# Per-use columns for the vector engine's wait-carrying scratch tile in the gated cross-attention and LoRA-FFN block

A Trainium2 kernel in raw Bass, reviewed for correctness before it was run.

## The reference

~~~python
import numpy as np
import jax
import jax.numpy as jnp
def _softmax(x, axis=-1):
    return jax.nn.softmax(x, axis=axis)
def _gelu(x):
    return jax.nn.gelu(x, approximate=True)
def _silu(x):
    return jax.nn.silu(x)
def _sigmoid(x):
    return jax.nn.sigmoid(x)
def _layernorm(x, axis=-1, eps=1e-05):
    m = jnp.mean(x, axis=axis, keepdims=True)
    v = jnp.var(x, axis=axis, keepdims=True)
    return (x - m) / jnp.sqrt(v + eps)
def _scatter_add(tgt, idx, src, axis=0):
    return tgt.at[idx].add(src)
def _segment_sum(src, seg, n):
    return jax.ops.segment_sum(src, seg, n)
kernel_name = 'mk_flamingo_gated_d1_seqx_r4_f548e4'
def setup_inputs(seed: int=0):
    np.random.seed(seed)
    _w = jnp.asarray
    def _rec_inputs():
        import jax
        import jax.numpy as jnp
        _rk = jax.random.key(seed)
        x = -0.000125 + 0.9999 * jax.random.normal(jax.random.fold_in(_rk, 1), (8, 256, 1024), jnp.float32)
        _lenS = 256 - jax.random.randint(jax.random.fold_in(_rk, 7), (8,), 0, max(1, 256 // 4) + 1, jnp.int32)
        _lenS2 = 256 - jax.random.randint(jax.random.fold_in(_rk, 8), (8,), 0, max(1, 256 // 4) + 1, jnp.int32)
        _ctx_4096P = jax.random.normal(jax.random.fold_in(_rk, 11), (8, 16, 1024), jnp.float32)
        _ctx_4096c = jax.random.dirichlet(jax.random.fold_in(_rk, 511), 0.3 * jnp.ones((16,), jnp.float32), (8, 256))
        _ctx_4096t = jnp.einsum('bsk,bkd->bsd', _ctx_4096c, _ctx_4096P)
        _ctx_4096t = _ctx_4096t * jax.lax.rsqrt(jnp.mean(jnp.square(_ctx_4096t)) + 1e-12) * 0.953939
        ctx_4096 = -1.52775e-05 + 0.999936 * (_ctx_4096t + 0.3 * jax.random.normal(jax.random.fold_in(_rk, 611), (8, 256, 1024), jnp.float32))
        _g = jax.random.normal(jax.random.fold_in(_rk, 9001), (2, 1), jnp.float32)
        _g = jnp.sign(_g) * jnp.maximum(jnp.abs(_g), 1.0) + (_g == 0) * 1.0
        g_xattn = _g[0]
        g_ffn = _g[1]
        return (x, ctx_4096, g_xattn, g_ffn)
    x, ctx_4096, g_xattn, g_ffn = _rec_inputs()
    def _L0_xattn_setup():
        import jax, jax.numpy as jnp
        import numpy as np
        B, C, D = (8, 256, 1024)
        GROUPS = 8
        ATTN_SCALE = 1.0
        RESID = 1.0
        EPS = 1e-05
        key = jax.random.key(seed)
        ks = jax.random.split(key, 9)
        s = 1.0 / np.sqrt(C)
        return {'inp_q': jax.random.normal(ks[0], (B, C, D), jnp.float32), 'inp_k': jax.random.normal(ks[1], (B, C, D), jnp.float32), 'inp_v': jax.random.normal(ks[2], (B, C, D), jnp.float32), 'Wt': jax.random.normal(ks[3], (C, C), jnp.float32) * s, 'Wp': jax.random.normal(ks[4], (C, C), jnp.float32) * s, 'Wg': jax.random.normal(ks[5], (C, C), jnp.float32) * s, 'Wz': jax.random.normal(ks[6], (C, C // GROUPS), jnp.float32) * s, 'gn_w': jax.random.normal(ks[7], (C,), jnp.float32), 'gn_b': jax.random.normal(ks[8], (C,), jnp.float32)}
    _L0_xattn_all = _L0_xattn_setup()
    _L0_xattn_in = {k: v for k, v in _L0_xattn_all.items() if k in ('Wt', 'Wp', 'Wg', 'Wz', 'gn_w', 'gn_b')}
    del _L0_xattn_all
    def _L0_ffn_setup():
        import jax, jax.numpy as jnp
        import numpy as np
        D_IN = 1024
        D_OUT = 1024
        RANK = 16
        NUM_EXPERTS = 8
        TOP_K = 2
        SCALING = 32.0 / RANK
        key = jax.random.key(seed)
        ks = jax.random.split(key, 6)
        x = jax.random.normal(ks[0], (4, 512, D_IN), dtype=jnp.float32)
        W_base = jax.random.normal(ks[1], (D_OUT, D_IN), dtype=jnp.float32) * (1.0 / np.sqrt(D_IN))
        b_base = jax.random.normal(ks[2], (D_OUT,), dtype=jnp.float32) * 0.01
        W_router = jax.random.normal(ks[3], (NUM_EXPERTS, D_IN), dtype=jnp.float32) * 0.01
        A_stack = jax.random.uniform(ks[4], (NUM_EXPERTS, RANK, D_IN), dtype=jnp.float32, minval=-1.0, maxval=1.0) * (1.0 / np.sqrt(D_IN))
        B_stack = jax.random.normal(ks[5], (NUM_EXPERTS, D_OUT, RANK), dtype=jnp.float32) * 0.02
        return {'x': x, 'W_base': W_base, 'b_base': b_base, 'W_router': W_router, 'A_stack': A_stack, 'B_stack': B_stack}
    _L0_ffn_all = _L0_ffn_setup()
    _L0_ffn_in = {k: v for k, v in _L0_ffn_all.items() if k in ('W_base', 'b_base', 'W_router', 'A_stack', 'B_stack')}
    del _L0_ffn_all
    return {'x': x, 'ctx_4096': ctx_4096, 'g_xattn': g_xattn, 'g_ffn': g_ffn, 'L0_xattn_Wt': _L0_xattn_in['Wt'], 'L0_xattn_Wp': _L0_xattn_in['Wp'], 'L0_xattn_Wg': _L0_xattn_in['Wg'], 'L0_xattn_Wz': _L0_xattn_in['Wz'], 'L0_xattn_gn_w': _L0_xattn_in['gn_w'], 'L0_xattn_gn_b': _L0_xattn_in['gn_b'], 'L0_ffn_W_base': _L0_ffn_in['W_base'], 'L0_ffn_b_base': _L0_ffn_in['b_base'], 'L0_ffn_W_router': _L0_ffn_in['W_router'], 'L0_ffn_A_stack': _L0_ffn_in['A_stack'], 'L0_ffn_B_stack': _L0_ffn_in['B_stack']}
def reference(x, ctx_4096, g_xattn, g_ffn, L0_xattn_Wt, L0_xattn_Wp, L0_xattn_Wg, L0_xattn_Wz, L0_xattn_gn_w, L0_xattn_gn_b, L0_ffn_W_base, L0_ffn_b_base, L0_ffn_W_router, L0_ffn_A_stack, L0_ffn_B_stack):
    import jax
    import jax.numpy as jnp
    def _L0_xattn_ref(inp_q, inp_k, inp_v, Wt, Wp, Wg, Wz, gn_w, gn_b):
        import jax, jax.numpy as jnp
        import numpy as np
        B, C, D = (8, 256, 1024)
        GROUPS = 8
        ATTN_SCALE = 1.0
        RESID = 1.0
        EPS = 1e-05
        residual = inp_v * RESID
        t = jnp.einsum('oc,bcd->bod', Wt, inp_v)
        p = jnp.einsum('oc,bcd->bod', Wp, inp_q)
        g = jnp.einsum('oc,bcd->bod', Wg, inp_k)
        b, c, d = t.shape
        cg = c // GROUPS
        tg = t.reshape(b, GROUPS, cg * d)
        pg = p.reshape(b, GROUPS, cg * d)
        gg = g.reshape(b, GROUPS, cg * d)
        att = jnp.sum(pg * gg, axis=-1, keepdims=True) * ATTN_SCALE
        x = (att * tg).reshape(b, c, d)
        xg = x.reshape(b, GROUPS, cg, d)
        Wzg = Wz.reshape(GROUPS, cg, cg)
        y = jnp.einsum('goi,bgid->bgod', Wzg, xg).reshape(b, c, d)
        yg = y.reshape(b, GROUPS, cg * d)
        mu = jnp.mean(yg, axis=-1, keepdims=True)
        var = jnp.var(yg, axis=-1, keepdims=True)
        yn = ((yg - mu) * jax.lax.rsqrt(var + EPS)).reshape(b, c, d)
        return yn * gn_w[None, :, None] + gn_b[None, :, None] + residual
    def _L0_ffn_ref(x, W_base, b_base, W_router, A_stack, B_stack):
        import jax, jax.numpy as jnp
        import numpy as np
        D_IN = 1024
        D_OUT = 1024
        RANK = 16
        NUM_EXPERTS = 8
        TOP_K = 2
        SCALING = 32.0 / RANK
        orig_shape = x.shape
        xf = x.reshape(-1, D_IN)
        logits = xf @ W_router.T
        probs = jax.nn.softmax(logits, axis=-1)
        topk_p, topk_i = jax.lax.top_k(probs, TOP_K)
        topk_p = topk_p / jnp.sum(topk_p, axis=-1, keepdims=True)
        combine = jnp.sum(jax.nn.one_hot(topk_i, NUM_EXPERTS, dtype=xf.dtype) * topk_p[..., None], axis=1)
        h = jnp.einsum('nd,erd->ner', xf, A_stack)
        h = h * combine[..., None]
        lora_out = jnp.einsum('ner,eor->no', h, B_stack) * SCALING
        base_out = xf @ W_base.T + b_base
        out = base_out + lora_out
        return out.reshape(orig_shape[:-1] + (D_OUT,))
    x = x + jnp.tanh(g_xattn[0]) * _L0_xattn_ref(_layernorm(x, axis=-1), ctx_4096, ctx_4096, L0_xattn_Wt, L0_xattn_Wp, L0_xattn_Wg, L0_xattn_Wz, L0_xattn_gn_w, L0_xattn_gn_b)
    x = x + jnp.tanh(g_ffn[0]) * _L0_ffn_ref(_layernorm(x, axis=-1), L0_ffn_W_base, L0_ffn_b_base, L0_ffn_W_router, L0_ffn_A_stack, L0_ffn_B_stack)
    return x
_drawn_inputs = setup_inputs
def setup_inputs(seed=0):
    import zlib
    import numpy as np
    out = dict(_drawn_inputs(seed))
    spreads = {}
    factors = {'L0_ffn_b_base': 8.0}
    for name, (base, spread) in spreads.items():
        noise = np.random.default_rng([zlib.crc32(name.encode()), seed]).standard_normal(out[name].shape)
        drawn = base * np.exp(spread * noise) if base else spread * noise
        out[name] = jnp.asarray(drawn.astype(out[name].dtype))
    for name, factor in factors.items():
        out[name] = (out[name] * factor).astype(out[name].dtype)
    return out
~~~

## The kernel before

This version failed with a data race:

~~~text
RaceCondition: Single-core race (core 0)
WRITE(carrier) without proper synchronization with prior op WRITE(carrier) which is DVE instruction #54, but this WRITE is only synchronized with DVE instructions through #51.
Prior Instruction I-728 : DVE Memset wait:S[y_chain]>=1 out=[dt.float32@carrier_set:[[2, 128], [1, 2]]] mode=Const constant=0 
Current Instruction I-732 : DVE Memset wait:S[x_stats_done]>=3 out=[dt.float32@carrier_set:[[2, 128], [1, 2]]] mode=Const constant=0 
~~~

Parts that the change does not touch are left out, as marked.

~~~python
from contextlib import ExitStack
import concourse.bass as bass
from concourse import mybir
ALU = mybir.AluOpType
ACT = mybir.ActivationFunctionType
AX = mybir.AxisListType
F32 = mybir.dt.float32
F32R = mybir.dt.float32r
P = 128
EPS = 1e-5
TOP_K = 2
TINY = 1.2e-38
def gated_block_kernel(nc, x, ctx, g_both, wt, wp_t, wg_t, wz_t, gn_cols,
                       w_ext_t, b_base, b_stack_t, out):
    NB, C, D = x.shape
    T = C // P
    GROUPS, CG = wz_t.shape[0], wz_t.shape[1]
    NF = 512
    HALVES = D // NF
    PAIRS = T * HALVES
    KD = D // P
    WEXT = w_ext_t.shape[1]
    ER = b_stack_t.shape[0]
    E = WEXT - ER - D
    R = ER // E
    LORA_SCALE = 32.0 / R
    BASE = ER + E
    CHUNKS = [(0, BASE + 256), (BASE + 256, BASE + 640), (BASE + 640, WEXT)]
    NQ = 2 * T
    QB = KD // 2
    KH = KD // 2
    PIECES = 2 * len(CHUNKS) + 1
    PARTS = ((0, 0), (1, 0), (0, 1))
    assert T == 2 and HALVES == 2 and CG == 32 and ER == P and KD == 8
    x_v = x.rearrange("b (t p) d -> b p t d", p=P)
    ctx_v = ctx.rearrange("b (t p) d -> b p t d", p=P)
    out_v = out.rearrange("b (t p) d -> b p t d", p=P)
    with ExitStack() as stack:
        def sb(name, shape, dt=F32):
            return stack.enter_context(nc.sbuf_tensor(name, shape, dt))
        def sem(name):
            return stack.enter_context(nc.semaphore(name))
        def split(name, shape):
            return [sb(name + "_hi", shape, F32R), sb(name + "_lo", shape, F32R)]
        w_ext = split("w_ext", [P, KD, WEXT])
        b_up = split("b_up", [P, D])
        w_m = split("w_m", [P, T, C])
        w_p = split("w_p", [P, T, C])
        w_g = split("w_g", [P, T, C])
        tf_bias = sb("tf_bias", [P, D])
        x_raw = sb("x_raw", [P, T, D])
        ctx_raw = sb("ctx_raw", [P, T, D])
        xn = sb("xn", [P, D])
        g_sb = xn[:, :].rearrange("p (s n) -> p s n", s=2)
        xs = split("xs", [P, T, D])
        cs = split("cs", [P, T, D])
        w_sum = sb("w_sum", [P, T, D])
        y0 = sb("y0", [P, T, D])
        x1 = sb("x1", [P, T, D])
        xt = split("xt", [P, KD, C])
        late = sb("late", [P, max(T * D + D, 2 * KH * (BASE + 256))])
        resid = late[:, 0:T * D].rearrange("p (t d) -> p t d", t=T)
        fin = late[:, T * D:T * D + D]
        hc = sb("hc", [P, T, ER])
        hct = split("hct", [P, T, P])
        raw = x1[:, :, :].rearrange("p t d -> p (t d)")
        wt_raw = raw[:, 0:T * C].rearrange("p (t c) -> p t c", t=T)
        wz_raw = raw[:, T * C:T * C + T * CG].rearrange("p (t c) -> p t c", t=T)
        early_xn = [x1[:, t, :] for t in range(T)]
        WPLACE = KH * max(hi - lo for lo, hi in CHUNKS)
        place = [late[:, n * WPLACE:(n + 1) * WPLACE] for n in range(2)]
        wg_raw, wp_raw = [at[:, 0:T * C].rearrange("p (t c) -> p t c", t=T) for at in place]
        wz_diag = y0[:, 0, 0:T * P].rearrange("p (t c) -> p t c", t=T)
        ident = sb("ident", [P, P])
        group_ones = sb("group_ones", [P, P])
        tie = sb("tie", [P, E, E])
        minus_half = sb("minus_half", [P, T])
        gates = sb("gates", [P, 2])
        tg = sb("tg", [P, 2])
        gn_wb = sb("gn_wb", [P, 2, T])
        gn_tg = sb("gn_tg", [P, 2, T])
        carrier = sb("carrier", [P, 2])
        x_stats = sb("x_stats", [P, T, HALVES, 6])
        x_mv = sb("x_mv", [P, T, 2])
        x_var = sb("x_var", [P, T])
        x_rstd = sb("x_rstd", [P, T])
        y_stats = sb("y_stats", [P, T, HALVES, 6])
        row_sums = sb("row_sums", [P, T, 4])
        att = sb("att", [P, T])
        g_mean = sb("g_mean", [P, T])
        dev = sb("dev", [P, T])
        dev2 = sb("dev2", [P, T])
        row_var = sb("row_var", [P, T])
        att2 = sb("att2", [P, T])
        att_w = sb("att_w", [P, T])
        g_var = sb("g_var", [P, T])
        g_var_eps = sb("g_var_eps", [P, T])
        g_rstd = sb("g_rstd", [P, T])
        gn_scale = sb("gn_scale", [P, T])
        gn_drop = sb("gn_drop", [P, T])
        gn_shift = sb("gn_shift", [P, T])
        x1_stats = sb("x1_stats", [P, T, HALVES, 6])
        x1_mv = sb("x1_mv", [P, T, 2])
        x1_neg_mean = sb("x1_neg_mean", [P, T])
        x1_var = sb("x1_var", [P, T])
        x1_rstd = sb("x1_rstd", [P, T])
        fin_scale = sb("fin_scale", [P, T])
        fin_shift = sb("fin_shift", [P, T])
        logit = sb("logit", [P, T, E])
        neg_max = sb("neg_max", [P, T])
        prob = sb("prob", [P, T, E])
        diff = sb("diff", [P, T, E, E])
        beats = sb("beats", [P, T, E, E])
        rank = sb("rank", [P, T, E])
        top = sb("top", [P, T, E])
        top_sum = sb("top_sum", [P, T])
        top_inv = sb("top_inv", [P, T])
        combine = sb("combine", [P, T, E])
        bank = [stack.enter_context(nc.psum_tensor(f"bank{n}", [P, NF], F32)) for n in range(8)]
        tr_bank = [bank[0], bank[1]]
        first_bank = [bank[2], bank[3]]
        p_bank, g_bank = [bank[4], bank[6]], [bank[5], bank[7]]
        y_bank = [bank[4], bank[5], bank[6], bank[7]]
        rest_bank = [[bank[4], bank[5]], [bank[6], bank[7]]]
        small_loaded = sem("small_loaded")
        gn_loaded = sem("gn_loaded")
        wz_cleared = sem("wz_cleared")
        wz_placed = sem("wz_placed")
        wp_loaded = sem("wp_loaded")
        wg_loaded = sem("wg_loaded")
        wt_wz_loaded = sem("wt_wz_loaded")
        bias_loaded = sem("bias_loaded")
        piece_loaded = [sem(f"place{n}_loaded") for n in range(2)]
        piece_split = [sem(f"place{n}_split") for n in range(2)]
        tanh_done = sem("tanh_done")
        consts_ready = sem("consts_ready")
        consts_filled = sem("consts_filled")
        ident_zeroed = sem("ident_zeroed")
        ident_ready = sem("ident_ready")
        m_done = sem("m_done")
        wp_hi = sem("wp_hi")
        wg_hi = sem("wg_hi")
        wp_ready = sem("wp_ready")
        wg_ready = sem("wg_ready")
        wm_hi = sem("wm_hi")
        wm_ready = sem("wm_ready")
        piece_hi = sem("piece_hi")
        gn_tg_ready = sem("gn_tg_ready")
        tf_bias_ready = sem("tf_bias_ready")
        x_loaded = [sem(f"x{t}_loaded") for t in range(T)]
        ctx_loaded = [sem(f"ctx{t}_loaded") for t in range(T)]
        x_var_ready = sem("x_var_ready")
        x_rstd_ready = sem("x_rstd_ready")
        xn_ready = sem("xn_ready")
        x_hi_ready = sem("x_hi_ready")
        x_lo_ready = sem("x_lo_ready")
        c_hi_ready = sem("c_hi_ready")
        c_lo_ready = sem("c_lo_ready")
        w_sum_ready = sem("w_sum_ready")
        p_done = sem("p_done")
        g_done = sem("g_done")
        g_copied = sem("g_copied")
        att_part = sem("att_part")
        y_done = sem("y_done")
        y_copied = sem("y_copied")
        means_ready = sem("means_ready")
        means_summed = sem("means_summed")
        vars_ready = sem("vars_ready")
        vars_summed = sem("vars_summed")
        g_var_ready = sem("g_var_ready")
        g_rstd_ready = sem("g_rstd_ready")
        x1_ready = sem("x1_ready")
        x1_var_ready = sem("x1_var_ready")
        x1_rstd_ready = sem("x1_rstd_ready")
        x1c_ready = sem("x1c_ready")
        resid_ready = sem("resid_ready")
        xt_done = sem("xt_done")
        xt_hi_ready = sem("xt_hi_ready")
        xt_lo_ready = sem("xt_lo_ready")
        first_done = sem("first_done")
        fin_scalars_ready = sem("fin_scalars_ready")
        gate_in_ready = sem("gate_in_ready")
        exp_done = sem("exp_done")
        hc_ready = sem("hc_ready")
        hct_done = sem("hct_done")
        hct_hi_ready = sem("hct_hi_ready")
        hct_lo_ready = sem("hct_lo_ready")
        ffn_done = sem("ffn_done")
        banks_read = sem("banks_read")
        added = sem("added")
        stored = sem("stored")
        CREDIT = 2 * T
        tail_done = sem("tail_done")
        tail_scaled = sem("tail_scaled")
        tail_added = sem("tail_added")
        x_stats_done = sem("x_stats_done")
        x_mv_done = sem("x_mv_done")
        y_chain = sem("y_chain")
        gn_chain = sem("gn_chain")
        x1_chain = sem("x1_chain")
        gate_chain = sem("gate_chain")
        def opening(b):
            return isinstance(b, int) and b == 0
        def count(per_batch, b, k):
            return per_batch * b + k
        def credited(per_batch, b, k):
            return 1 + count(per_batch, b, k)
        def banks_read_by(b, t):
            return CREDIT + T * b + t + 1
        def piece_parts(n):
            if n == PIECES - 1:
                return [w[:, :] for w in b_up]
            (lo, hi), k = CHUNKS[n // 2], n % 2 * KH
            return [w[:, k:k + KH, lo:hi] for w in w_ext]
        def piece_raw(n):
            if n == PIECES - 1:
                return place[n % 2][:, 0:D]
            lo, hi = CHUNKS[n // 2]
            return place[n % 2][:, 0:KH * (hi - lo)].rearrange("p (k n) -> p k n", k=KH)
        block = stack.enter_context(nc.Block())
        @block.sync
        def _(sp):
            def load_ctx(b, t):
                sp.dma_start(ctx_raw[:, t, :], ctx_v[b][:, t, :]).then_inc(ctx_loaded[t], 16)
            def load_x(b, t):
                sp.dma_start(x_raw[:, t, :], x_v[b][:, t, :]).then_inc(x_loaded[t], 16)
            def load(b):
# ... lines 228 to 386 left out
                act.wait_ge(g_done, count(PAIRS, b, n + 1))
                if n >= 2 or not opening(b):
                    act.wait_ge(att_part, count(PAIRS, b, n - 1))
                nc.scalar.activation(g_sb[:, n % 2, :], g_bank[n % 2][:, :], ACT.Copy).then_inc(g_copied, 1)
            def y_copy(b, n):
                act.wait_ge(y_done, count(PAIRS, b, n + 1))
                m, h = n // HALVES, n % HALVES
                nc.scalar.activation(y0[:, m, h * NF:(h + 1) * NF], y_bank[n][:, :], ACT.Copy)\
                    .then_inc(y_copied, 1)
            def x1_center(b, t):
                act.wait_ge(x1_var_ready, count(T, b, t + 1))
                nc.scalar.activation(y0[:, t, :], x1[:, t, :], ACT.Identity, bias=x1_neg_mean[:, t:t + 1])\
                    .then_inc(x1c_ready, 1)
            def xt_high(b, q):
                t, h = q // 2, q % 2
                act.wait_ge(xt_done, count(NQ, b, q + 1))
                nc.scalar.activation(xt[0][:, h * QB:(h + 1) * QB, t * P:(t + 1) * P],
                                     tr_bank[q % 2][:, :].rearrange("p (k n) -> p k n", k=QB), ACT.Copy)\
                    .then_inc(xt_hi_ready, 1)
            def exps(b, t):
                act.wait_ge(gate_in_ready, count(T, b, t + 1))
                nc.scalar.activation(prob[:, t, :], logit[:, t, :], ACT.Exp, bias=neg_max[:, t:t + 1])\
                    .then_inc(exp_done, 1)
            def hct_high(b, t):
                act.wait_ge(hct_done, count(T, b, t + 1))
                nc.scalar.activation(hct[0][:, t, :], tr_bank[1][:, 0:P], ACT.Copy).then_inc(hct_hi_ready, 1)
            def finish(b, t):
                act.wait_ge(fin_scalars_ready, count(1, b, 1))
                act.wait_ge(stored, credited(16 * T, b, 16 * t))
                act.wait_ge(ffn_done, count(T, b, t + 1))
                banks = [first_bank[t][:, BASE:CHUNKS[0][1]]]
                banks += [rest_bank[t][n][:, 0:CHUNKS[n + 1][1] - CHUNKS[n + 1][0]] for n in range(2)]
                for (lo, hi), src in zip(CHUNKS, banks):
                    last = nc.scalar.activation(fin[:, max(lo - BASE, 0):hi - BASE], src, ACT.Identity,
                                                bias=fin_shift[:, t:t + 1], scale=fin_scale[:, t:t + 1])
                last.then_inc(banks_read, 1)
            def finish_last():
                t = T - 1
                act.wait_ge(stored, credited(16 * T, NB - 1, 16 * t))
                for n, (lo, hi) in enumerate(CHUNKS):
                    src = first_bank[t][:, BASE:hi] if n == 0 else rest_bank[t][n - 1][:, 0:hi - lo]
                    if n < len(CHUNKS) - 1:
                        act.wait_ge(tail_done, n + 1)
                    else:
                        act.wait_ge(ffn_done, T * NB)
                    nc.scalar.activation(fin[:, max(lo - BASE, 0):hi - BASE], src, ACT.Identity,
                                         bias=fin_shift[:, t:t + 1], scale=fin_scale[:, t:t + 1])\
                        .then_inc(tail_scaled, 1)
            act.sem_inc(banks_read, CREDIT)
            for free in (hct_lo_ready, added, stored):
                act.sem_inc(free, 1)
            act.dma_start(wt_raw, wt.rearrange("(t p) c -> p t c", p=P)).then_inc(wt_wz_loaded, 16)
            act.dma_start(wz_raw, wz_t.rearrange("(t q) i o -> (q i) t o", t=T)).then_inc(wt_wz_loaded, 16)
            act.dma_start(gates[:, :], g_both.partition_broadcast(P)).then_inc(small_loaded, 16)
            def piece_high(n):
                act.wait_ge(piece_loaded[n % 2], 16 * (n // 2 + 1))
                nc.scalar.activation(piece_parts(n)[0], piece_raw(n), ACT.Copy).then_inc(piece_hi, 1)
            ctx_high(0, 0)
            act.wait_ge(wg_loaded, 16)
            nc.scalar.activation(w_g[0][:, :, :], wg_raw, ACT.Copy).then_inc(wg_hi, 1)
            act.wait_ge(m_done, 1)
            nc.scalar.activation(w_m[0][:, :, :], bank[0][:, :].rearrange("p (t c) -> p t c", t=T), ACT.Copy)\
                .then_inc(wm_hi, 1)
            ctx_high(0, 1)
            act.wait_ge(small_loaded, 16)
            nc.scalar.activation(tg[:, :], gates[:, :], ACT.Tanh).then_inc(tanh_done, 1)
            g_copy(0, 0)
            act.wait_ge(wp_loaded, 16)
            nc.scalar.activation(w_p[0][:, :, :], wp_raw, ACT.Copy).then_inc(wp_hi, 1)
            x_high(0, 0, early_xn[0])
            g_copy(0, 1)
            y_copy(0, 0)
            y_copy(0, 1)
            y_copy(0, 2)
            x_high(0, 1, early_xn[1])
            y_copy(0, 3)
            act.wait_ge(g_done, PAIRS)
            ctx_high(1, 0)
            ctx_high(1, 1)
            g_copy(0, 2)
            g_copy(0, 3)
            x_high(1, 0, early_xn[0])
            piece_high(0)
            x_high(1, 1, early_xn[1])
            g_copy(1, 0)
            g_copy(1, 1)
            piece_high(1)
            x1_center(0, 0)
            xt_high(0, 0)
            xt_high(0, 1)
            x1_center(0, 1)
            def step(i, prepare, first=False):
                for n in range(PAIRS):
                    if not (first and n < 2):
                        g_copy(i, n)
                    if n == 2 or n == 1 and not first:
                        xt_high(i - 1, 2 * n - 2)
                        xt_high(i - 1, 2 * n - 1)
                    if first and n in (1, 2):
                        piece_high(n + 1)
                for n in range(PAIRS):
                    y_copy(i, n)
                    if first and n % 2:
                        piece_high(4 + n // 2)
                    if n == 1 and prepare:
                        x_high(i + 1, 0, xn[:, :])
                if first:
                    x_high(i + 1, 1, xn[:, :])
                if prepare:
                    ctx_high(i + 1, 0)
                    ctx_high(i + 1, 1)
                    if not first:
                        x_high(i + 1, 1, xn[:, :])
                exps(i - 1, 0)
                if first:
                    piece_high(6)
                exps(i - 1, 1)
                hct_high(i - 1, 0)
                x1_center(i, 0)
                finish(i - 1, 0)
                x1_center(i, 1)
                hct_high(i - 1, 1)
                finish(i - 1, 1)
            step(1, True, first=True)
            with act.Fori(2, NB - 1) as i:
                step(i, True)
            step(NB - 1, False)
            for q in range(NQ):
                xt_high(NB - 1, q)
            exps(NB - 1, 0)
            exps(NB - 1, 1)
            hct_high(NB - 1, 0)
            finish(NB - 1, 0)
            hct_high(NB - 1, 1)
            finish_last()
        @block.vector
        def _(dve):
            xn_whole = xn[:, :]
            def x_stat(b, t):
                dve.wait_ge(x_loaded[t], count(16, b, 16))
                for h in range(HALVES):
                    last = nc.vector.bn_stats(x_stats[:, t, h, :], x_raw[:, t, h * NF:(h + 1) * NF])
                last.then_inc(x_stats_done, 1)
            def x_scalars(b, t):
                dve.wait_ge(x_stats_done, count(T, b, t + 1))
                nc.vector.memset(carrier[:, :], 0.0)
                nc.vector.bn_aggr(x_mv[:, t, :], x_stats[:, t, :, :]).then_inc(x_mv_done, 1)
                dve.wait_ge(x_mv_done, count(T, b, t + 1))
                nc.vector.tensor_scalar(x_var[:, t:t + 1], x_mv[:, t, 1:2], EPS, None, ALU.add)\
                    .then_inc(x_var_ready, 1)
            def x_norm(b, t, normed):
                dve.wait_ge(x_rstd_ready, count(T, b, t + 1))
                if t == 0 and normed is xn_whole:
                    dve.wait_ge(att_part, count(PAIRS, b, 0))
                nc.vector.tensor_scalar(normed, x_raw[:, t, :], x_mv[:, t, 0:1], x_rstd[:, t:t + 1],
                                        ALU.subtract, ALU.mult).then_inc(xn_ready, 1)
            def x_low(b, t, normed):
                dve.wait_ge(x_hi_ready, count(T, b, t + 1))
                nc.vector.tensor_tensor(xs[1][:, t, :], normed, xs[0][:, t, :].bitcast(F32), ALU.subtract)\
                    .then_inc(x_lo_ready, 1)
            def sum_inputs(b, tiles=range(T)):
                for t in tiles:
                    dve.wait_ge(ctx_loaded[t], count(16, b, 16))
                    dve.wait_ge(x_loaded[t], count(16, b, 16))
                    nc.vector.scalar_tensor_tensor(w_sum[:, t, :], ctx_raw[:, t, :], tg[:, 0:1], x_raw[:, t, :],
                                                   ALU.mult, ALU.add).then_inc(w_sum_ready, 1)
            def att_sum(b, n):
                m, h = n // HALVES, n % HALVES
                dve.wait_ge(p_done, count(PAIRS, b, n + 1))
                dve.wait_ge(g_copied, count(PAIRS, b, n + 1))
                g = g_sb[:, n % 2, :]
                nc.vector.tensor_tensor_reduce(g, p_bank[n % 2][:, :], g, 1.0, 0.0, ALU.mult, ALU.add,
                                               row_sums[:, m, h:h + 1]).then_inc(att_part, 1)
            def y_stat(b, n):
                m, h = n // HALVES, n % HALVES
                dve.wait_ge(y_copied, count(PAIRS, b, n + 1))
                last = nc.vector.bn_stats(y_stats[:, m, h, :], y0[:, m, h * NF:(h + 1) * NF])
                if n == PAIRS - 1:
                    last.then_inc(y_chain, 1)
            def y_means(b):
                dve.wait_ge(y_chain, count(1, b, 1))
                nc.vector.memset(carrier[:, :], 0.0)
                for m in range(T):
                    last = nc.vector.bn_aggr(row_sums[:, m, 2:4], y_stats[:, m, :, :])
                last.then_inc(means_ready, 1)
            def group_means(b):
                def link(ins, k):
                    ins.then_inc(gn_chain, 1)
                    dve.wait_ge(gn_chain, count(6, b, k))
                sums = bank[0][:, 0:3 * T].rearrange("p (t k) -> p t k", t=T)
                dve.wait_ge(means_summed, count(1, b, 1))
                nc.vector.tensor_reduce(att[:, :], sums[:, :, 0:2], AX.X, ALU.add)
                link(nc.vector.tensor_scalar(g_mean[:, :], sums[:, :, 2], 1.0 / CG, None, ALU.mult), 1)
                nc.vector.tensor_tensor(att2[:, :], att[:, :], att[:, :], ALU.mult)
                link(nc.vector.tensor_tensor(dev[:, :], row_sums[:, :, 2], g_mean[:, :], ALU.subtract), 2)
                nc.vector.tensor_tensor(att_w[:, :], att[:, :], gn_tg[:, 0, :], ALU.mult)
                link(nc.vector.tensor_tensor(dev2[:, :], dev[:, :], dev[:, :], ALU.mult), 3)
                nc.vector.tensor_tensor(row_var[:, :], dev2[:, :], row_sums[:, :, 3], ALU.add)\
                    .then_inc(vars_ready, 1)
            def group_var(b):
                def link(ins, k):
                    ins.then_inc(gn_chain, 1)
                    dve.wait_ge(gn_chain, count(6, b, k))
                dve.wait_ge(vars_summed, count(1, b, 1))
                link(nc.vector.scalar_tensor_tensor(g_var[:, :], bank[0][:, 0:T], 1.0 / CG, att2[:, :],
                                                    ALU.mult, ALU.mult), 4)
                nc.vector.tensor_scalar(g_var_eps[:, :], g_var[:, :], EPS, None, ALU.add)\
                    .then_inc(g_var_ready, 1)
            def group_scalars(b):
                def link(ins, k):
                    ins.then_inc(gn_chain, 1)
                    dve.wait_ge(gn_chain, count(6, b, k))
                dve.wait_ge(g_rstd_ready, count(1, b, 1))
                link(nc.vector.tensor_tensor(gn_scale[:, :], att_w[:, :], g_rstd[:, :], ALU.mult), 5)
                link(nc.vector.tensor_tensor(gn_drop[:, :], gn_scale[:, :], g_mean[:, :], ALU.mult), 6)
                nc.vector.tensor_tensor(gn_shift[:, :], gn_tg[:, 1, :], gn_drop[:, :], ALU.subtract)
            def x1_sum(b, t):
                if t == 0:
                    dve.wait_ge(w_sum_ready, count(T, b, T))
                    if not opening(b):
                        dve.wait_ge(x1c_ready, count(T, b, 0))
                        dve.wait_ge(resid_ready, count(T, b, 0))
                nc.vector.scalar_tensor_tensor(x1[:, t, :], y0[:, t, :], gn_scale[:, t:t + 1],
                                               w_sum[:, t, :], ALU.mult, ALU.add).then_inc(x1_ready, 1)
            def x1_stat(b, t):
                dve.wait_ge(x1_ready, count(T, b, t + 1))
                for h in range(HALVES):
                    last = nc.vector.bn_stats(x1_stats[:, t, h, :], x1[:, t, h * NF:(h + 1) * NF])
                last.then_inc(x1_chain, 1)
                dve.wait_ge(x1_chain, count(2 * T, b, 2 * t + 1))
                nc.vector.memset(carrier[:, :], 0.0)
                nc.vector.bn_aggr(x1_mv[:, t, :], x1_stats[:, t, :, :]).then_inc(x1_chain, 1)
                dve.wait_ge(x1_chain, count(2 * T, b, 2 * t + 2))
                nc.vector.tensor_scalar(x1_neg_mean[:, t:t + 1], x1_mv[:, t, 0:1], -1.0, None, ALU.mult)
                nc.vector.tensor_scalar(x1_var[:, t:t + 1], x1_mv[:, t, 1:2], EPS, None, ALU.add)\
                    .then_inc(x1_var_ready, 1)
            def xt_low(b, q):
                t, h = q // 2, q % 2
                at = (slice(None), slice(h * QB, (h + 1) * QB), slice(t * P, (t + 1) * P))
                dve.wait_ge(xt_hi_ready, count(NQ, b, q + 1))
                nc.vector.tensor_tensor(xt[1][at], tr_bank[q % 2][:, :].rearrange("p (k n) -> p k n", k=QB),
                                        xt[0][at].bitcast(F32), ALU.subtract).then_inc(xt_lo_ready, 1)
            def fin_scalars(b):
                dve.wait_ge(x1_rstd_ready, count(1, b, 1))
                dve.wait_ge(banks_read, banks_read_by(b - 1, T - 1))
                nc.vector.tensor_scalar(fin_scale[:, :], x1_rstd[:, :], tg[:, 1:2], None, ALU.mult)
                nc.vector.tensor_copy(fin_shift[:, :], gn_shift[:, :]).then_inc(fin_scalars_ready, 1)
            def gate(b, t):
                def link(ins, k):
                    ins.then_inc(gate_chain, 1)
                    dve.wait_ge(gate_chain, count(7 * T, b, 7 * t + k))
                dve.wait_ge(first_done, count(T, b, t + 1))
                link(nc.vector.tensor_scalar(logit[:, t, :], first_bank[t][:, ER:BASE], x1_rstd[:, t:t + 1],
                                             None, ALU.mult), 1)
                nc.vector.tensor_reduce(neg_max[:, t:t + 1], logit[:, t, :], AX.X, ALU.max, negate=True)\
                    .then_inc(gate_in_ready, 1)
                link(nc.vector.tensor_tensor(diff[:, t, :, :],
                                             logit[:, t, :].unsqueeze(1).broadcast_to((P, E, E)),
                                             logit[:, t, :].unsqueeze(2).broadcast_to((P, E, E)),
                                             ALU.subtract), 2)
                link(nc.vector.tensor_tensor(beats[:, t, :, :], diff[:, t, :, :], tie[:, :, :], ALU.is_ge), 3)
                link(nc.vector.tensor_reduce(rank[:, t, :], beats[:, t, :, :], AX.X, ALU.add), 4)
                dve.wait_ge(exp_done, count(T, b, t + 1))
                link(nc.vector.scalar_tensor_tensor(top[:, t, :], rank[:, t, :], TOP_K - 0.5, prob[:, t, :],
                                                    ALU.is_lt, ALU.mult, accum_out=top_sum[:, t:t + 1]), 5)
                link(nc.vector.reciprocal(top_inv[:, t:t + 1], top_sum[:, t:t + 1]), 6)
                link(nc.vector.tensor_scalar(combine[:, t, :], top[:, t, :], top_inv[:, t:t + 1], LORA_SCALE,
                                             ALU.mult, ALU.mult), 7)
                nc.vector.tensor_tensor(hc[:, t, :].rearrange("p (e r) -> p e r", e=E),
                                        first_bank[t][:, 0:ER].rearrange("p (e r) -> p e r", e=E),
                                        combine[:, t, :].unsqueeze(2).broadcast_to((P, E, R)),
                                        ALU.mult).then_inc(hc_ready, 1)
            def hct_low(b, t):
                dve.wait_ge(hct_hi_ready, count(T, b, t + 1))
                nc.vector.tensor_tensor(hct[1][:, t, :], tr_bank[1][:, 0:P], hct[0][:, t, :].bitcast(F32),
                                        ALU.subtract).then_inc(hct_lo_ready, 1)
            nc.vector.memset(wz_diag[:, :, :], 0.0).then_inc(wz_cleared, 1)
            nc.vector.memset(group_ones[:, :], 0.0)
            nc.vector.memset(tie[:, :, :], TINY).then_inc(consts_filled, 1)
            nc.vector.memset(minus_half[:, :], -0.5).then_inc(consts_ready, 1)
            dve.wait_ge(consts_filled, 1)
            for q in range(P // CG):
                nc.vector.memset(group_ones[q * CG:(q + 1) * CG, q * CG:(q + 1) * CG], 1.0)
            for e in range(1, E):
                nc.vector.memset(tie[:, e, 0:e], 0.0)
            def ctx_low(b, t):
                dve.wait_ge(c_hi_ready, count(T, b, t + 1))
                nc.vector.tensor_tensor(cs[1][:, t, :], ctx_raw[:, t, :], cs[0][:, t, :].bitcast(F32),
                                        ALU.subtract).then_inc(c_lo_ready, 1)
            def piece_low(n):
                dve.wait_ge(piece_hi, n + 1)
                hi, lo = piece_parts(n)
                nc.vector.tensor_tensor(lo, piece_raw(n), hi.bitcast(F32), ALU.subtract)\
                    .then_inc(piece_split[n % 2], 1)
            dve.wait_ge(wt_wz_loaded, 32)
            dve.wait_ge(wz_cleared, 1)
            for q in range(P // CG):
                rows = slice(q * CG, (q + 1) * CG)
                last = nc.vector.tensor_copy(wz_diag[rows, :, rows], wz_raw[rows, :, :])
            last.then_inc(wz_placed, 1)
            ctx_low(0, 0)
            dve.wait_ge(wm_hi, 1)
            nc.vector.tensor_tensor(w_m[1][:, :, :], bank[0][:, :].rearrange("p (t c) -> p t c", t=T),
                                    w_m[0][:, :, :].bitcast(F32), ALU.subtract).then_inc(wm_ready, 1)
            ctx_low(0, 1)
            dve.wait_ge(tanh_done, 1)
            for t in range(T):
                x_stat(0, t)
                x_scalars(0, t)
                sum_inputs(0, [t])
                x_norm(0, t, early_xn[t])
            x_low(0, 0, early_xn[0])
            x_low(0, 1, early_xn[1])
            dve.wait_ge(gn_loaded, 16)
            nc.vector.tensor_scalar(gn_tg[:, :, :], gn_wb[:, :, :], tg[:, 0:1], None, ALU.mult)\
                .then_inc(gn_tg_ready, 1)
            y_stat(0, 0)
            y_stat(0, 1)
            att_sum(0, 0)
            y_stat(0, 2)
            att_sum(0, 1)
            y_stat(0, 3)
            att_sum(0, 2)
            x_stat(1, 0)
            att_sum(0, 3)
            y_means(0)
            x_scalars(1, 0)
            x_stat(1, 1)
            dve.wait_ge(x_lo_ready, count(T, 1, 0))
            x_norm(1, 0, early_xn[0])
            group_means(0)
            x_scalars(1, 1)
            x_norm(1, 1, early_xn[1])
            group_var(0)
            group_scalars(0)
            dve.wait_ge(x_lo_ready, count(T, 1, T))
            x1_sum(0, 0)
            x1_stat(0, 0)
            att_sum(1, 0)
            x1_sum(0, 1)
            x1_stat(0, 1)
            att_sum(1, 1)
            xt_low(0, 0)
            xt_low(0, 1)
            sum_inputs(1)
            dve.wait_ge(bias_loaded, 16)
            nc.vector.tensor_scalar(tf_bias[:, :], tf_bias[:, :], tg[:, 1:2], None, ALU.mult)\
                .then_inc(tf_bias_ready, 1)
            def step(i, prepare, first=False):
                for n in range(PAIRS):
                    if not (first and n < 2):
                        att_sum(i, n)
                    if n == 2 or n == 1 and not first:
                        xt_low(i - 1, 2 * n - 2)
                        xt_low(i - 1, 2 * n - 1)
                        if prepare and not first:
                            x_stat(i + 1, n - 1)
                    if first and n == 1:
                        piece_low(2)
                if first:
                    x_stat(i + 1, 0)
                    x_stat(i + 1, 1)
                if prepare:
                    for t in range(T):
                        x_scalars(i + 1, t)
                    x_norm(i + 1, 0, xn_whole)
                for n in range(PAIRS):
                    y_stat(i, n)
                y_means(i)
                if prepare:
                    x_low(i + 1, 0, xn_whole)
                    dve.wait_ge(x_lo_ready, count(T, i + 1, 1))
                    x_norm(i + 1, 1, xn_whole)
                if first:
                    piece_low(4)
                fin_scalars(i - 1)
# ... lines 763 to 955 left out
_OUT_SHAPE = (8, 256, 1024)
def kernel(x, ctx_4096, g_xattn, g_ffn, L0_xattn_Wt, L0_xattn_Wp, L0_xattn_Wg, L0_xattn_Wz, L0_xattn_gn_w,
# ... lines 958 to 976 left out
    for name, a in arrays.items():
        a = np.ascontiguousarray(a)
        feeds[f"in_{name}"] = a
        args.append(nc.dram_tensor(f"in_{name}", a.shape, mybir.dt.from_np(a.dtype), kind="ExternalInput").ap())
    out = nc.dram_tensor("out", _OUT_SHAPE, F32, kind="ExternalOutput").ap()
# ... lines 982 to 985 left out
~~~

## The change

The vector engine places a tiny memset in front of each `bn_aggr`, so that the memset holds the semaphore wait and the aggregate follows it in queue order. All of these memsets used to write one shared two-column tile. The change widens `carrier` to `2 * T + 1` columns and gives each kind of use its own: one per tile for the input statistics, one per tile for the `x1` statistics, and one for the group-norm means. Memsets from different chains then no longer touch the same bytes, and no new waits are needed.

~~~diff
--- before.py
+++ after.py
@@ -78,9 +78,9 @@
         gates = sb("gates", [P, 2])
         tg = sb("tg", [P, 2])
         gn_wb = sb("gn_wb", [P, 2, T])
         gn_tg = sb("gn_tg", [P, 2, T])
-        carrier = sb("carrier", [P, 2])
+        carrier = sb("carrier", [P, 2 * T + 1])
         x_stats = sb("x_stats", [P, T, HALVES, 6])
         x_mv = sb("x_mv", [P, T, 2])
         x_var = sb("x_var", [P, T])
         x_rstd = sb("x_rstd", [P, T])
@@ -528,9 +528,9 @@
                     last = nc.vector.bn_stats(x_stats[:, t, h, :], x_raw[:, t, h * NF:(h + 1) * NF])
                 last.then_inc(x_stats_done, 1)
             def x_scalars(b, t):
                 dve.wait_ge(x_stats_done, count(T, b, t + 1))
-                nc.vector.memset(carrier[:, :], 0.0)
+                nc.vector.memset(carrier[:, t:t + 1], 0.0)
                 nc.vector.bn_aggr(x_mv[:, t, :], x_stats[:, t, :, :]).then_inc(x_mv_done, 1)
                 dve.wait_ge(x_mv_done, count(T, b, t + 1))
                 nc.vector.tensor_scalar(x_var[:, t:t + 1], x_mv[:, t, 1:2], EPS, None, ALU.add)\
                     .then_inc(x_var_ready, 1)
@@ -564,9 +564,9 @@
                 if n == PAIRS - 1:
                     last.then_inc(y_chain, 1)
             def y_means(b):
                 dve.wait_ge(y_chain, count(1, b, 1))
-                nc.vector.memset(carrier[:, :], 0.0)
+                nc.vector.memset(carrier[:, 2 * T:2 * T + 1], 0.0)
                 for m in range(T):
                     last = nc.vector.bn_aggr(row_sums[:, m, 2:4], y_stats[:, m, :, :])
                 last.then_inc(means_ready, 1)
             def group_means(b):
@@ -613,9 +613,9 @@
                 for h in range(HALVES):
                     last = nc.vector.bn_stats(x1_stats[:, t, h, :], x1[:, t, h * NF:(h + 1) * NF])
                 last.then_inc(x1_chain, 1)
                 dve.wait_ge(x1_chain, count(2 * T, b, 2 * t + 1))
-                nc.vector.memset(carrier[:, :], 0.0)
+                nc.vector.memset(carrier[:, T + t:T + t + 1], 0.0)
                 nc.vector.bn_aggr(x1_mv[:, t, :], x1_stats[:, t, :, :]).then_inc(x1_chain, 1)
                 dve.wait_ge(x1_chain, count(2 * T, b, 2 * t + 2))
                 nc.vector.tensor_scalar(x1_neg_mean[:, t:t + 1], x1_mv[:, t, 0:1], -1.0, None, ALU.mult)
                 nc.vector.tensor_scalar(x1_var[:, t:t + 1], x1_mv[:, t, 1:2], EPS, None, ALU.add)\
~~~

## The check

The check is the build for the chip, then a run in the instruction-level simulator with its race detector on. The run must end, and the outputs must be finite and agree with the reference within bounds. The ways it can end:

A. it passes
B. a data race: two accesses to the same memory (SBUF, PSUM or DRAM) that nothing orders, a PSUM bank conflict among them
C. a semaphore race: a wait that different increments can meet, or an increment or clear that is not ordered with a wait and can change what the wait sees
D. deadlock or hang: instructions wait on each other for ever, whether the build finds the cycle, the simulator stops, or the run times out
E. NaN or inf turns up in an output or on the way
F. wrong values: finite, but they differ from the reference by more than the check allows
G. a read of memory that was never written or still holds another tile's data, or an access out of bounds
H. the build refuses the kernel: no space, an operand or instruction that the hardware rules do not allow, or a check of the builder such as low-precision accumulation
I. the chip stops the program with an error

## The review, before the run

**Carrier layout.** With `T == 2` the tile is `[P, 5]`. `x_scalars` writes `carrier[:, t:t + 1]` (columns 0 and 1). `x1_stat` writes `carrier[:, T + t:T + t + 1]` (columns 2 and 3). `y_means` writes `carrier[:, 2 * T:2 * T + 1]` (column 4). The ranges are disjoint and in bounds. The visible code never reads the tile, so only write-after-write matters.

**The reported pair.** In the opening, `y_means(0)` is followed directly by `x_scalars(1, 0)`. The latter's wait `x_stats_done >= 3` reaches only the second `bn_stats` of `x_stat(1, 0)`, issued before the `y_means` memset. The two memsets now write columns 4 and 0, so they no longer conflict.

**Each column against its own previous write.** The Trainium skill's "VectorE: DVE Perf Modes" says queue order alone does not make a same-engine read-after-write safe, and the printed report flags a same-engine write-after-write, so each reuse needs a wait or an explicit drain.
- Columns 0 and 1: the `bn_aggr` after the memset does `.then_inc(x_mv_done, 1)`, and `dve.wait_ge(x_mv_done, count(T, b, t + 1))` follows at once. That covers the memset before the next batch reuses the column.
- Columns 2 and 3: `x1_chain` does the same. Its counts are 1, 2, 3, 4 in batch 0 and 5 to 8 in batch 1, matching `count(2 * T, b, 2 * t + 1)` and `2 * t + 2`.
- Column 4: the last `bn_aggr` increments `means_ready`. `group_means` waits on `means_summed`, whose sums use those means, and then on `gn_chain` links from later DVE instructions. All this precedes `y_means(b + 1)`.

**Granularity of the checker.** The fix needs columns 4 and 0 of the one tile to count as separate. `att_sum(0, 0)` and `att_sum(0, 1)` write `row_sums[:, 0, 0:1]` and `[:, 0, 1:2]` with no visible DVE self-wait between them. The earlier run got past both, which supports tracking by access pattern.

**Does the memset still protect the aggregate?** The wait stays on the memset, and `bn_aggr` is behind it in the same queue. `x_scalars(0, 0)`, `x_scalars(0, 1)` and `y_means(0)` precede the second memset of the reported pair and use this form without complaint.

**DVE stream after the old failure point.**
- `group_means(0)`: `att` is read after link 1, `g_mean` after link 1, `dev` after link 2 and `dev2` after link 3. This is ordered.
- `group_var` and `group_scalars`: `att2` is covered by link 2, `att_w` by link 3 and `gn_drop` by link 6. The `gn_chain` total is 6 per batch, matching `count(6, b, k)`.
- `x1_sum(0, 0)` overwrites `early_xn[0]`, after `dve.wait_ge(x_lo_ready, count(T, 1, T))` = 4. The two `x_low(1, t)` increments are not in the visible DVE code, so another engine must supply them. The change does not touch this.
- `x_norm(2, 0, xn_whole)` overwrites the `g_sb` bytes, after `att_part` reaches 8.
- `x_norm(i + 1, 1, xn_whole)` follows `x_low(i + 1, 0)` and its `x_lo_ready` wait, so `xn` is free.
- `x1_neg_mean` is rewritten after the `x1c_ready` wait in `x1_sum`.

**Deadlock.** No wait or increment is added or removed. In `step(1)`, `piece_low(2)` waits for `piece_hi` 3, which ACT produces in order from pieces 0, 1 and 2. `piece_low(4)` waits for 5, which ACT reaches after `y_copy(1, 1)`. No cycle appears in the visible code.

**Space, shapes and numerics.** The tile grows by 12 bytes per partition. A `[P, 1]` fp32 memset is an ordinary operand. Its values feed nothing, so the result arithmetic is unchanged.

**Least trusted place.** The old run stopped in the opening, so the loop from batch 2, the tail and the left-out vector, Pool and PE code were not cleared by it. A full-width `carrier` write there, or a later unrelated race, would show only now. All three visible uses were converted, and the failing pair depended on the opening's unusual order. In `step`, the self-wait on `x_lo_ready` after `y_means` already covered its memset when another batch is prepared.

Chances: A 82%, B 8%, C 1%, D 2%, E 1%, F 3%, G 1%, H 1%, I 1%.

Forecast: A

## The result

The version passed the check.

## Why

**The reported pair.** In the opening, `y_means(0)` is followed directly by `x_scalars(1, 0)`, and both set a `carrier` memset. The second one's wait, `x_stats_done` at 3, is met by the last `bn_stats` of `x_stat(1, 0)`. That instruction is issued before the `y_means` memset, so the wait says nothing about the memset.

The earlier run reported exactly this as a write after a write "without proper synchronization". The two memsets now write `carrier[:, 2 * T:2 * T + 1]` (column 4) and `carrier[:, t:t + 1]` (column 0). The diff adds no wait and changes only `carrier`. The earlier run failed at this pair and this run passes, so splitting the bytes is what removed the report.

**Each column against its own previous use.** Distinct columns do not help if a column races with itself a batch later.
- Columns 0 and 1: the `bn_aggr` after the memset ends in `.then_inc(x_mv_done, 1)`, and `dve.wait_ge(x_mv_done, count(T, b, t + 1))` comes next. The later use of the column is behind that wait.
- Columns 2 and 3: the `bn_aggr` increments `x1_chain`, and `dve.wait_ge(x1_chain, count(2 * T, b, 2 * t + 2))` follows. The waits run 1, 2, 3, 4 in batch 0 and 5 to 8 in batch 1, against four increments per batch.
- Column 4: the next write is one batch away. `group_means` waits on `means_summed` and then on the first `gn_chain` link, which a later vector instruction raises. That orders the old memset before the next `y_means`. In the loop the position of this call lies in the lines left out, and there the pass is the evidence.

**Range and overlap.** `T` is asserted to be 2, so the tile has five columns, and the slices give 0–1, 2–3 and 4. A width of `2 * T` would have put column 4 out of bounds. Leaving `y_means` on `carrier[:, :]`, or moving it to column 0, would have kept the reported overlap. Either slip is read from the code; not run.

**The aggregate's protection.** The memset still stands between the wait and `bn_aggr`. The tool text shows the wait on it: `DVE Memset wait:S[y_chain]>=1`. Nothing in the visible code reads `carrier`, so there the zeros reach no result.

**Progress and values.** No wait, increment or arithmetic instruction changed. The pass covers the loop, the tail and the left-out engine code, which the earlier run had not shown to be clean.

**Not settled.** The passing run does not show how near any other pair is to an unordered access. It also does not show whether giving only `y_means` its own column would have been enough. From the visible order it looks so, since the memsets of `x_scalars` and `x1_stat` are each closed by a wait of their own; not run.

## On a chip

No chip run is shown, so timing on silicon and any ordering effect the race detector does not model stay open. The Trainium skill's page "VectorE: DVE Perf Modes" warns that back-to-back vector instructions can read stale data without a semaphore or an intervening instruction; the visible code keeps both a wait and a memset ahead of each `bn_aggr`.

## The review in hindsight

The forecast was right. The deciding step took the reported pair, showed the writes now fall in columns 4 and 0, and then asked of every column "Each column against its own previous write". That second question bears on whether the split holds across batches, and it was answered with named waits, though for column 4 in the loop the position of `group_means` lies in the lines left out.

One support was weaker than it could be. To show that neighbouring columns count as separate, the review used `row_sums` in `att_sum(0, 0)` and `att_sum(0, 1)`. Those two calls wait on `p_done` and `g_copied`, and the tensor-engine code behind `p_done` is left out, so an indirect order could not be excluded.

A cleaner witness was in plain sight. `x_stat` issues two `bn_stats` into adjacent parts of `x_stats` with no wait between them, and the opening runs it before the reported pair. Those parts are six fp32 columns wide, so they show that parts of one tile are tracked apart but do not test single 4-byte columns; the reported pair, now in columns 4 and 0, is not in neighbouring columns. The review also rightly named the code beyond the old stopping point as the least trusted place.

## What to carry to other kernels

When a race is fixed by giving each use its own slice of a scratch tile, check at least two things: that the slices of any two unordered uses are disjoint and in bounds, and that each slice's next write is behind a wait or an explicit drain that covers its last write and, if the slice is read, its last read. A wait met by an instruction issued before the earlier write does not order that write, even on the same engine. A run that stopped at a race has not cleared the code after it, so trace that code afresh.
